# A change to a kernel

A Trainium2 kernel in raw Bass. Each change is traced through the code before it is run; then its result is given, and at the end why.

## The inputs

From the reference program:

~~~python
kernel_name = 'mk_decoder_postln_d2_seqx_r8_0d206c'
~~~

The reference program's inputs, by name, type and shape:

~~~text
x: float32 [2, 512, 128]
ctx_768: float32 [2, 32, 96]
mask_BxS2_bk0: bool [2, 32]
mask_BxS_bf1: bool [2, 512]
mask_BxS2_bf1: bool [2, 32]
L0_attn_W_in: float32 [512, 128]
L0_attn_conv_w: float32 [256, 1, 4]
L0_attn_conv_b: float32 [256]
L0_attn_W_gates: float32 [512, 256]
L0_attn_b_gates: float32 [512]
L0_attn_forget_base: float32 [256]
L0_attn_W_out: float32 [128, 256]
L0_attn_gamma1: float32 [128]
L0_attn_gamma2: float32 [128]
L0_attn_W_grow: float32 [512, 128]
L0_attn_W_shrink: float32 [128, 256]
L0_xattn_W_q: float32 [128, 512]
L0_xattn_W_k: float32 [96, 512]
L0_xattn_W_v: float32 [96, 512]
L0_xattn_W_o: float32 [512, 128]
L0_xattn_b_o: float32 [128]
L0_ffn_w_ln1: float32 [128]
L0_ffn_w_ln2: float32 [128]
L0_ffn_W_kvd: float32 [128, 32]
L0_ffn_W_qd: float32 [128, 32]
L0_ffn_W_ku: float32 [32, 64]
L0_ffn_W_qu: float32 [32, 64]
L0_ffn_W_vu: float32 [32, 128]
L0_ffn_W_ropeq: float32 [32, 64]
L0_ffn_W_ropek: float32 [128, 64]
L0_ffn_W_o: float32 [128, 128]
L0_ffn_Wg_s: float32 [128, 128]
L0_ffn_Wu_s: float32 [128, 128]
L0_ffn_Wd_s: float32 [128, 128]
L0_ffn_Wg_r: float32 [7, 128, 128]
L0_ffn_Wu_r: float32 [7, 128, 128]
L0_ffn_Wd_r: float32 [7, 128, 128]
L0_ffn_W_router: float32 [128, 7]
L0_ffn_routing_bias: float32 [7]
L1_attn_A: float32 [128, 16]
L1_attn_Wd: float32 [128, 128]
L1_attn_bd: float32 [128]
L1_attn_Wb: float32 [16, 128]
L1_attn_bb: float32 [16]
L1_attn_Wc: float32 [16, 128]
L1_attn_bc: float32 [16]
L1_xattn_Wq: float32 [128, 128]
L1_xattn_Wk: float32 [96, 128]
L1_xattn_Wv: float32 [96, 128]
L1_xattn_W_film_in: float32 [128, 256]
L1_xattn_b_film_in: float32 [256]
L1_xattn_W_film_out: float32 [128, 256]
L1_xattn_b_film_out: float32 [256]
L1_xattn_g_norm_in: float32 [128]
L1_xattn_b_norm_in: float32 [128]
L1_xattn_g_norm_out: float32 [128]
L1_xattn_b_norm_out: float32 [128]
L1_xattn_g_ffn: float32 [128]
L1_xattn_b_ffn: float32 [128]
L1_xattn_W1: float32 [128, 512]
L1_xattn_b1: float32 [512]
L1_xattn_W2: float32 [512, 128]
L1_xattn_b2: float32 [128]
L1_xattn_log_dt: float32 [128]
L1_xattn_A_re: float32 [128, 64]
L1_xattn_A_im: float32 [128, 64]
L1_xattn_C_re: float32 [128, 64]
L1_xattn_C_im: float32 [128, 64]
L1_xattn_D_skip: float32 [128]
L1_xattn_mod_gate: float32 []
L1_ffn_gate_w: float32 [8, 128]
L1_ffn_wg: float32 [8, 128, 176]
L1_ffn_wu: float32 [8, 128, 176]
L1_ffn_wd: float32 [8, 176, 128]
L1_ffn_swg: float32 [128, 352]
L1_ffn_swu: float32 [128, 352]
L1_ffn_swd: float32 [352, 128]
~~~

## The kernel

This version passes the check below. Parts that the changes do not touch are left out, as marked.

~~~python
import math
from contextlib import ExitStack
import concourse.bass as bass
import numpy as np
from concourse import mybir
F32 = mybir.dt.float32
BF16 = mybir.dt.bfloat16
U8 = mybir.dt.uint8
U32 = mybir.dt.uint32
ALU = mybir.AluOpType
ACT = mybir.ActivationFunctionType
X = mybir.AxisListType.X
B, T, D = 2, 512, 128
NT = T // 128
J = 32
CD = 96
H0, H1 = 8, 4
NH, HD = 16, 8
GH = 8
E0, E1 = 7, 8
U0 = E0 + 1
I1 = 176
R1 = E1 * I1
N1 = R1 + 2 * I1
UB1 = -(-N1 // 128)
RB1 = R1 // 128
NS = 16
PA, PB_ = 16, 32
NF = 512
NFB = NF // 128
BIG = 2.0 ** 100
TWO_PI = 6.2831845
ROUND = 1.5 * 2.0 ** 23
C6 = 6
KROWS = C6 * HD + 3
def _ln(t):
    return [f"{t}.sq", f"{t}.l", f"{t}.r"]
_U = list(range(U0))
_N = list(range(NS))
_K = list(range(UB1))
_HP = list(range(NH // 2))
_ATT_PE = [x for h in range(NH // 2) for x in
           [f"st{h}.X", f"st{h}.Y", f"st{h}.Z"] + ([f"vp{h - 1}"] if h else [])] + [f"vp{NH // 2 - 1}"]
STEPS = {
    "pe": [
# ... lines 46 to 50 left out
        "f1.ss", "rt", "wt", *[f"{n}{u}" for u in range(U0 + 1) for n in ("fg", "fu", "fw", "fd")
                               if not (u == 0 and n == "fd") and not (u == U0 and n != "fd")
                               and not (u == U0 - 1 and n == "fw")],
        "ln3.c", "ln3.v", "bc", "de", *[f"{n}{i}" for i in range(NS + 1) for n in ("bn", "cn", "yn")
                                        if not (i == 0 and n == "yn") and not (i == NS and n != "yn")],
        "ln4.c", "ln4.v", "xb.s", "xb.t", "fl0", "fl1", "fl2", "fl3", "lni.c", "lni.v", "xit",
        "inv", "lnf.c", "lnf.v", "w10", "w11", "w12", "w13", "w2", "lno.c", "lno.v", "ln5.c", "ln5.v",
        "rt1", "wt1", *[f"{n}{k}" for k in range(UB1 + 1) for n in ("eg", "eu", "ew", "ed")
                        if not (k == 0 and n == "ed") and not (k == UB1 and n != "ed")
                        and not (k >= RB1 and n == "ew")],
        "ln6.c", "ln6.v"],
    "act": [
# ... lines 63 to 66 left out
        "f1.sq", "f1.l", "f1.n", "f1.m", "f1.r", "rt", "wt", *[f"sl{u}" for u in _U], *_ln("ln3"),
        "bc", "ab", "ex", "sp", *[f"{n}{i}" for i in _N for n in ("aa", "bb")], *_ln("ln4"),
        "xb.e", "xb.a", "s0", "s1", "s2", "s3", *_ln("lni"), "lni.g", "xit", *_ln("lnf"), "lnf.g",
        "u0", "u1", "u2", "u3", *_ln("lno"), "lno.g", *_ln("ln5"), "rt1", "wt1", *[f"el{k}" for k in _K],
        *_ln("ln6")],
    "dve": [
# ... lines 73 to 78 left out
        "xf", "lg", "pd", "pr", "gt", "ge", "gx", "gm", "rk", "we", "ws", "wi", "wn", "wh", "wr", "wm", "wl",
        *[f"{n}{u}" for u in _U for n in ("hu", "hw") if not (u == U0 - 1 and n == "hw")], "s3", "X3",
        "bh", "br", "bm", "bs", "bl", "rl", *[f"{n}{i}" for i in _N for n in ("sc", "hc")], "s4", "X4",
        "xb.m", "xb.d", "xb.u", "xb.i", "xb.k", "xb.p", "lni.x", "sk", "fo", "fp", "xt",
        "lnf.x", "xt2", "lno.x", "s5", "X5",
        "mx", "ms", "su", "iv", "pr1", "gt1", "ge1", "gx1", "gm1", "rk1", "we1", "ws1", "wa1", "wi1", "wn1",
        "wh1", "wr1", "wm1", "wl1",
        *[f"{n}{k}" for k in _K for n in ("eu", "ew") if not (k >= RB1 and n == "ew")], "s6", "X6"],
    "pool": ["dl", "dx", *[f"by{i}" for i in _N], "lni.z", "xin"],
}
_HALF = (0, 1)
STEPS_W = {
    "pe": ["kv", "m0", "v0", "k1", "m1", "f0", "f1", *[f"kp{c}" for c in range(8)], "kt", "kf0", "kf1",
           *[f"xf{c}{i}" for c in _HALF for i in _HALF]],
    "act": ["fb.a", "fb.e", "fb.l", "kv0", "kv", "v0", "k1", "vr", "dt", "th", "sh", "sy",
            *[f"{n}{c}" for c in _HALF for n in ("eQ", "eP", "sQ", "s1", "s2")], *[f"kp{c}" for c in range(8)],
            "kl", "kf0", "kf1"],
    "dve": ["km", "kb0", "kb1", "tm", "m0a", "m0b", "m1", "VF0", "VF1", *[f"dc{i}" for i in range(1, 27)],
            *[f"{n}{c}" for c in _HALF for n in ("rr", "ii", "ri", "ir", "yr", "yi")]],
    "pool": ["va0", "va1", "fb.r", "fb.s", "fb.c", "bh", "bf", "bf1", "zr", "zi", "u",
             "u2", "ka", "kb", "kc", "kd", "ke", "kf",
             *[f"{n}{c}" for c in _HALF for n in ("tQ", "aQ", "tP", "aP", "kQ", "mQ", "gQ", "k1", "n1", "g1",
                                                   "k2", "n2", "g2", "Q", "T1", "T2", "U1", "U2", "P")]],
}
def layouts():
    groups = {
        "vec": [("g1", 1), ("g2", 1), ("cw", 8), ("cb", 2), ("bg", 4), ("fb", 2), ("bo", 1), ("wl1", 1), ("wl2", 1),
                ("A", NS), ("bd", 1), ("bBC", 1), ("gni", 1), ("bni", 1), ("gff", 1), ("bff", 1), ("gno", 1),
                ("bno", 1), ("b1", 4), ("b2", 1), ("bfi", 4), ("Ds", 1), ("mg", 1), ("eps", 1), ("q25", 1),
                ("one", 1), ("phq", 1), ("ph1", 1), ("ph2", 1), ("rb", NT * E0), ("tri0", E0 * E0),
                ("tri1", E1 * E1)],
        "hawk": [("Win", 512), ("Wga", 1024), ("Wou", 256), ("Wgr", 512), ("Wsh", 256)],
        "xa0": [("Wk", 512), ("Wv", 512), ("WqT", 512), ("Wo", 512), ("ctx", B * J)],
        "sq": [("Cm", 128), ("ones", 128), ("id", 128)],
        "mla": [("lat", 64), ("kx", 128), ("kr", 128), ("ks", 128), ("q", 128), ("qs", 128), ("v", 128), ("o", 128),
                ("COSk", T), ("SINk", T), ("COSq", T), ("SINq", T)],
        "moe0": [("g", 128 * U0), ("u", 128 * U0), ("d", 128 * U0), ("r", E0)],
        "late": [("Wd", 128), ("WBC", 96), ("WqT", 128), ("Wk", 128), ("Wv", 128), ("film", 512), ("W1", 512),
                 ("W2", 512), ("gate", E1)],
        "s4d": [("Are", 128), ("Aim", 128), ("Cre", 128), ("Cim", 128), ("ldt", 128), ("lb", PB_), ("la", PA)],
        "dft": [("F", NT * 2 * NF), ("G", 2 * NF // 128 * T)],
        "ffn1": [("g", 128 * UB1), ("u", 128 * UB1), ("d", 128 * UB1)],
        "bf": [("id", 128), ("mS", 128), ("mT", 128), ("one", 128)],
        "sel0": [("s", 128 * E0)],
        "selA": [("s", 128 * 2 * NS)],
        "sel1": [("s", 128 * RB1)],
    }
    out = {}
    for g, items in groups.items():
        at, d = 0, {}
        for name, n in items:
            d[name] = (at, n)
            at += n
        out[g] = (d, at)
    return out
BF_GROUPS = ("bf", "sel0", "selA", "sel1")
def build(nc, dram, out):
    lay = layouts()
    with ExitStack() as ctx:
        def sb(name, shape, dt=F32):
            return ctx.enter_context(nc.sbuf_tensor(name, shape, dt))
        lanes = (0, 1, "w")
        sems = {(e, l): ctx.enter_context(nc.semaphore(f"{e}_steps_{l}")) for e in STEPS for l in lanes}
        order = {(e, l): (STEPS_W if l == "w" else STEPS)[e] for e in STEPS for l in lanes}
        place = {k: {n: i + 1 for i, n in enumerate(v)} for k, v in order.items()}
        for k, v in order.items():
            assert len(place[k]) == len(v), k
        said = {k: 0 for k in order}
        def done(engine, lane, name):
            k = (engine, lane)
            assert place[k][name] == said[k] + 1, (k, name, "expected", order[k][said[k]])
            said[k] += 1
            return sems[k], 1
        def after(engine, lane, name):
            return sems[engine, lane], place[engine, lane][name]
        loads = {n: ctx.enter_context(nc.semaphore(f"load_{n}")) for n in
                 ["x0", "x1", "vec", "hawk", "xa0", "sq", "mla", "moe0", "late", "s4d", "dft", "ffn1", "bf", "sel0",
                  "selA", "sel1", "km", "kr", "tm"]}
        stack = {(w, b): ctx.enter_context(nc.semaphore(f"stack_{w}{b}")) for w in "kqm" for b in range(B)}
        kshuf = ctx.enter_context(nc.semaphore("kernel_rows_moved"))
        stored = ctx.enter_context(nc.semaphore("stored"))
        PS = ctx.enter_context(nc.psum_tensor("PS", [128, 8, T], F32))
        RA = sb("RA", [128, lay["hawk"][1] + lay["xa0"][1]])
        RR = sb("RR", [128, 16384])
        SL = 16
        AR = [sb(f"AR{b}", [128, SL, T]) for b in range(B)]
        def flat(b, i, j):
            return AR[b][:, i:j, :].rearrange("p a t -> p (a t)")
        tiles = {}
        for g, (d, n) in lay.items():
            if g == "hawk":
                tiles[g] = RA[:, 0:n]
            elif g == "xa0":
                tiles[g] = RA[:, lay["hawk"][1]:lay["hawk"][1] + n]
            elif g == "moe0":
                tiles[g] = RA[:, 0:n]
            elif g == "sel0":
                at = lay["moe0"][1] + 1
                tiles[g] = RA[:, at:at + n // 2].bitcast(BF16)
            elif g == "dft":
                tiles[g] = RR[:, 0:n]
            elif g == "ffn1":
                tiles[g] = RR[:, 8192:8192 + n]
            elif g == "selA":
                tiles[g] = RR[:, 13600:13600 + n // 2].bitcast(BF16)
            elif g == "sel1":
                tiles[g] = RR[:, 15648:15648 + n // 2].bitcast(BF16)
            elif g == "s4d":
                tiles[g] = flat(1, 14, 16)[:, 0:n]
            else:
                tiles[g] = sb(f"W_{g}", [128, n], BF16 if g in BF_GROUPS else F32)[:, :]
        def w(group, name, a=0, n=None):
            c, full = lay[group][0][name]
            return tiles[group][:, c + a:c + a + (full if n is None else n)]
        def vec(name, i=0):
            return w("vec", name, i, 1)
        Xin = [sb(f"x_in{b}", [128, T]) for b in range(B)]
        kmask_w, krow_w, tmask_w = (sb("kmask", [128, B * H0 * J // 4], U32), sb("krow", [1, B * (H0 + H1) * J // 4], U32),
                                    sb("tmask", [128, B * NT // 4], U32))
        kmask, krow, tmask = (m[:, :].bitcast(U8) for m in (kmask_w, krow_w, tmask_w))
        tmaskf = sb("tmaskf", [128, B * NT])
        krowb = sb("krowb", [1, B * (H0 + H1) * J], BF16)
        pre = flat(0, 11, 14)
        kmaskf, KTs, VTs, K1s, Vrep = (pre[:, 0:512], pre[:, 512:768], pre[:, 768:1024], pre[:, 1024:1088],
                                       pre[:, 1088:1344])
        M0 = sb("M0", [128, B, H0 * J])
        V0 = sb("V0", [128, B, 2, 128])
        M1 = sb("M1", [128, B, H1 * J])
        VF = sb("VF", [128, B, 512])
        small = sb("small", [128, 64])
        fcoef, bhalf, bfilm = small[:, 0:2], small[:, 2:6], small[:, 6:10]
        fb_r, fb_a, fb_e, fb_l = small[:, 10:12], small[:, 12:14], small[:, 14:16], small[:, 16:18]
        st = [sb(f"stats{b}", [128, 1024]) for b in range(B)]
        spb = [sb(f"parts{b}", [128, NT, 48], BF16) for b in range(B)]
        wT = [sb(f"wT{b}", [48, T], BF16) for b in range(B)]
        Vaug = [sb(f"Vaug{b}", [128, NT, NH, HD + 1]) for b in range(B)]
        KL = sb("KL", [128, NT, 128])
        Kf = sb("Kf", [128, 2, NFB, 128])
        QT = RR[:, 0:4096].rearrange("p (d l) -> p d l", l=PB_)
        PT = RR[:, 4096:6144].rearrange("p (d l) -> p d l", l=PA)
        Ksb = RR[0:PA, 6144:10240]
        Kdl = RR[:, 10240:10752]
        KV = [[RR[:, (2 * b + i) * 4096:(2 * b + i + 1) * 4096].bitcast(BF16).rearrange("p (h t) -> p h t", h=NH)
               for b in range(B)] for i in range(2)]
        Kst, Qst = KV
        P = [flat(s_, 11, 16) for s_ in range(2)]
        XT = flat(0, 11, 13).rearrange("p (j b d) -> p j b d", j=NT, b=B)
        Yf = flat(1, 11, 15).rearrange("p (c f n) -> p c f n", c=2, f=NFB)
        Zt = flat(0, 13, 15).rearrange("p (c n) -> p c n", c=2)
        def A(b, i):
            return AR[b][:, i, :]
        def S(b, c, n):
            return st[b][:, c:c + n]
        def dct(i):
            return flat(1, 11, 14)[:, 128 * i:128 * i + 128]
        def tb(name):
            at, l = {"tQ": (6144, PB_), "gQ": (8192, PB_), "eQ": (10240, PB_),
                     "tP": (12288, PA), "g1": (13312, PA), "g2": (14336, PA), "eP": (15360, PA)}[name]
            return RR[:, at:at + 64 * l].rearrange("p (d l) -> p d l", l=l)
        def bank(i):
            return PS[:, i, :]
        def own(b, i):
            return PS[:, 4 * b + i, :]
        def grid(ap, k):
            return ap.rearrange("p (a k) -> p a k", k=k)
        def over(ap, shape, at):
            return ap.unsqueeze(at).to_broadcast(shape)
        half = [[flat(b, 8, 11)[:, 256 * i:256 * i + 256].bitcast(BF16) for i in range(6)] for b in range(B)]
        KP = [half[b][0:3] for b in range(B)]
        QP = [half[b][3:6] for b in range(B)]
        block = ctx.enter_context(nc.Block())
        @block.sync
        def _(sp):
            def load(name, dst, src=None):
                sp.dma_start(dst, dram[name] if src is None else src).then_inc(loads[name], 16)
            load("x0", Xin[0][:, :], dram["x"][:, 0:T])
            load("vec", tiles["vec"])
            load("sq", tiles["sq"])
            load("hawk", tiles["hawk"])
            load("x1", Xin[1][:, :], dram["x"][:, T:2 * T])
            load("s4d", tiles["s4d"])
            load("km", kmask_w[:, :])
            load("kr", krow_w[:, :])
            load("tm", tmask_w[:, :])
            load("xa0", tiles["xa0"])
            load("late", tiles["late"])
            load("bf", tiles["bf"])
            load("mla", tiles["mla"])
            def parts(which, b):
                dst, hi, mid, lo, rows = {
                    "k": (Kst[b], KP[b][0], KP[b][1], KP[b][2], "hmhlhm"),
                    "q": (Qst[b], QP[b][0], QP[b][1], QP[b][2], "hhmhlm")}[which]
                for c, part in enumerate(rows):
                    src = {"h": hi, "m": mid, "l": lo}[part]
                    sp.dma_start(dst[c * HD:(c + 1) * HD, :, :], src).then_inc(stack[which, b], 16)
            sp.wait_ge(*after("act", "w", "kp7"))
            for a in range(PA):
                sp.dma_start(Kdl[:, PB_ * a:PB_ * a + PB_], Ksb[a:a + 1, :].rearrange("p (d l) -> p d l", l=PB_))\
                    .then_inc(kshuf, 16)
            for b in range(B):
                sp.wait_ge(*after("pe", "w", "kt"))
                if b == 0:
                    for q in range(B):
                        sp.dma_start(Kst[q][C6 * HD:KROWS, :, :], dram["ones"].rearrange("p (h t) -> p h t", h=NH))\
                            .then_inc(stack["k", q], 16)
                sp.wait_ge(*after("dve", b, "kl"))
                parts("k", b)
                sp.wait_ge(*after("dve", b, "ql"))
                parts("q", b)
            for b in range(B):
                sp.wait_ge(*after("pe", b, "xa.o"))
            load("moe0", tiles["moe0"])
            load("sel0", tiles["sel0"])
            for b in range(B):
                sp.wait_ge(*after("act", b, "nmt"))
                sp.dma_start(Qst[b][C6 * HD:KROWS, :, :], wT[b][:, :]).then_inc(stack["m", b], 16)
            for b in range(B):
                sp.wait_ge(*after("pe", b, f"st{NH // 2 - 1}.Z"))
            load("selA", tiles["selA"])
            load("dft", tiles["dft"])
            load("ffn1", tiles["ffn1"])
            load("sel1", tiles["sel1"])
            for b in range(B):
                sp.wait_ge(*after("dve", b, "X6"))
                sp.dma_start(out[:, b * T:(b + 1) * T], Xin[b][:, :]).then_inc(stored, 16)
            sp.wait_ge(stored, 16 * B)
        @block.tensor
        def _(pe):
            mm, tr = nc.tensor.matmul, nc.tensor.transpose
            def layernorm(b, t, ready, i=0):
                pe.wait_ge(*ready)
                mm(own(b, i), w("sq", "Cm"), A(b, 0), start=True, stop=True).then_inc(*done("pe", b, f"{t}.c"))
                pe.wait_ge(*after("act", b, f"{t}.sq"))
                mm(own(b, i + 1), w("sq", "ones"), A(b, 1), start=True, stop=True).then_inc(*done("pe", b, f"{t}.v"))
            def squares(b, t, i):
                pe.wait_ge(*after("act", b, f"{t}.sq"))
                mm(own(b, i), w("sq", "ones"), A(b, 1), start=True, stop=True).then_inc(*done("pe", b, f"{t}.ss"))
            pe.wait_ge(loads["xa0"], 16)
            ctxT = w("xa0", "ctx")
# ... lines 318 to 349 left out
            for h in range(H1):
                p0 = 32 * h
                last = mm(bank(1 + h)[:, 0:64] if h < 3 else bank(7)[:, 0:64],
                          w("late", "WqT")[p0:p0 + 32, :], K1s[p0:p0 + 32, :], start=True, stop=True)
            last.then_inc(*done("pe", "w", "m1"))
# ... lines 355 to 396 left out
            for b in range(B):
                layernorm(b, "ln1", after("dve", b, "s1"), 1)
            pe.wait_ge(loads["bf"], 16)
            pe.wait_ge(*after("dve", "w", "kb1"))
            for b in range(B):
                pe.wait_ge(*after("dve", b, "X1"))
                for p in range(2):
                    for i in range(2):
                        c = own(b, p)[:, 256 * i:256 * i + 256]
                        mm(c, Xin[b][:, 128 * (2 * p + i):128 * (2 * p + i) + 128], M0[:, b, :], start=True, stop=False)
                        last = mm(c, w("bf", "one")[0:1, :], krowb[:, 256 * b:256 * b + 256], start=False, stop=True)
                    last.then_inc(*done("pe", b, f"xa.s{p}"))
            for b in range(B):
                for p in range(2):
                    pe.wait_ge(*after("dve", b, f"xa.p{p}"))
                    for g in range(2):
                        for i in range(2):
                            tt = 128 * (2 * p + i)
                            last = tr(own(b, 2 + g)[:, tt:tt + 128],
                                      A(b, 2 + p)[:, 256 * i + 128 * g:256 * i + 128 * g + 128], w("sq", "id"))
                    last.then_inc(*done("pe", b, f"xa.t{p}"))
            for b in range(B):
# ... lines 419 to 434 left out
            for j in range(NT):
                last = tr(bank(0)[:, 128 * j:128 * j + 128], Kdl[:, 128 * j:128 * j + 128], w("sq", "id"))
            last.then_inc(*done("pe", "w", "kt"))
            pe.wait_ge(loads["mla"], 16)
# ... lines 439 to 459 left out
            def max_unit(b, pair, u):
# ... lines 461 to 465 left out
                segs = {"A": [(hs[0], 3, 0)], "B": [(hs[0], 2, 0), (hs[0], 0, 384)],
                        "C": [(hs[1], 3, 0)], "D": [(hs[1], 2, 0), (hs[1], 0, 384)],
                        "E": [(hs[0], 1, 0), (hs[1], 1, 256)]}[u]
                rows = C6 * HD
                for h, qt, c in segs:
                    n_ = 128 * (qt + 1)
                    mm(ring[:, c:c + n_], Qst[b][0:rows, h, 128 * qt:128 * qt + 128], Kst[b][0:rows, h, 0:n_],
                       start=True, stop=False)
                    last = mm(ring[:, c + n_ - 128:c + n_], w("bf", "id"), w("bf", "mS"), start=False, stop=True)
                last.then_inc(*done("pe", b, f"mx{pair}.{u}"))
            def score_unit(b, pair, u):
# ... lines 477 to 483 left out
                for h, kb, c in segs:
                    n_ = T - 128 * kb
                    o = bank(first + c // T)[:, c % T:c % T + n_]
                    mm(o, Kst[b][0:KROWS, h, 128 * kb:128 * kb + 128], Qst[b][0:KROWS, h, 128 * kb:T],
                       start=True, stop=False)
                    last = mm(o[:, 0:128], w("bf", "id"), w("bf", "mT"), start=False, stop=True)
                last.then_inc(*done("pe", b, f"st{pair}.{u}"))
            def values(b, pair):
# ... lines 492 to 499 left out
                for i in range(2):
                    h = 2 * pair + i
                    for qt in range(NT):
                        for kb in range(qt + 1):
                            col = (2048 + 256 * i if kb == 2 else 1024 * i + base[kb][0]) + 128 * (qt - kb)
                            c = (qt * GH + h % GH) * (HD + 1)
                            last = mm(bank(7)[:, c:c + HD + 1], P[pair % 2][:, col:col + 128], Vaug[b][:, kb, h, :],
                                      start=(kb == 0), stop=(kb == qt))
                last.then_inc(*done("pe", b, f"vp{pair}"))
            def minus_max(b):
                pe.wait_ge(*after("dve", b, "nl"))
                for i in range(NT):
                    last = tr(bank(0).bitcast(BF16)[0:48, 128 * i:128 * i + 128], spb[b][:, i, :], w("bf", "id"))
                last.then_inc(*done("pe", b, "nmt"))
            def attention_out(b):
                for g in range(NH // GH):
                    pe.wait_ge(*after("dve", b, f"y{g}"))
                for i in range(NT):
                    last = tr(bank(0)[:, 128 * i:128 * i + 128], A(b, 4)[:, 128 * i:128 * i + 128], w("sq", "id"))
                last.then_inc(*done("pe", b, "yt"))
                pe.wait_ge(*after("act", b, "yt"))
                mm(bank(1), w("mla", "o"), A(b, 5), start=True, stop=True).then_inc(*done("pe", b, "mo"))
# ... lines 522 to 560 left out
            attention_out(1)
            def route(b, r, group, name, n, i):
                for t in range(NT):
                    last = mm(own(b, i)[:, n * t:n * t + n], A(b, 2)[:, 128 * t:128 * t + 128], w(group, name),
                              start=True, stop=True)
                last.then_inc(*done("pe", b, r))
            def turn_weights(b, name, ready, n, i):
                pe.wait_ge(*ready)
                for t in range(NT):
                    last = tr(own(b, i).bitcast(BF16)[0:n, 128 * t:128 * t + 128], spb[b][:, t, 0:n], w("bf", "id"))
                last.then_inc(*done("pe", b, name))
            pe.wait_ge(loads["moe0"], 16)
            pe.wait_ge(loads["sel0"], 16)
            pe.wait_ge(*after("dve", 1, "x2a"))
            for b in range(B):
# ... lines 576 to 579 left out
            for b in range(B):
                turn_weights(b, "wt", after("dve", b, "wl"), 3 * E0, 2)
            def unit(b, k, last_k, routed, group, sel, rows, x, n):
                g, u, ww, d = n
                if k <= last_k:
# ... lines 585 to 608 left out
            for b in range(B):
                layernorm(b, "ln3", after("dve", b, "s3"), 0)
            pe.wait_ge(loads["selA"], 16)
            for b in range(B):
                pe.wait_ge(*after("dve", b, "X3"))
# ... lines 614 to 640 left out
            def forward(o, c, f, rhs):
                for j in range(NT):
                    last = mm(o, w("dft", "F", 1024 * j + 512 * c + 128 * f, 128), rhs(j), start=(j == 0),
                              stop=(j == NT - 1))
                return last
# ... lines 646 to 666 left out
            for b in range(B):
                pe.wait_ge(*after("act", b, "s1"))
                mm(own(b, 0), w("sq", "Cm"), Xin[b][:, :], start=True, stop=True).then_inc(*done("pe", b, "lni.c"))
                pe.wait_ge(*after("act", b, "lni.sq"))
                mm(own(b, 1), w("sq", "ones"), A(b, 1), start=True, stop=True).then_inc(*done("pe", b, "lni.v"))
            for b in range(B):
                pe.wait_ge(*after("pool", b, "xin"))
# ... lines 674 to 719 left out
            pe.wait_ge(loads["ffn1"], 16)
            pe.wait_ge(loads["sel1"], 16)
            for b in range(B):
                pe.wait_ge(*after("act", b, "wt1"))
# ... lines 724 to 729 left out
        def _(act):
            def f(out_, in_, func, step, bias=0.0, scale=1.0):
                nc.scalar.activation(out_, in_, func, bias=bias, scale=scale).then_inc(*done("act", *step))
            def inverse_deviation(b, t, src, stat):
                act.wait_ge(*after("pe", b, f"{t}.c"))
                f(A(b, 1), src, ACT.Square, (b, f"{t}.sq"))
                act.wait_ge(*after("pe", b, f"{t}.v"))
                f(A(b, 7), stat, ACT.Ln, (b, f"{t}.l"), scale=1.0 / D, bias=vec("eps"))
                act.wait_ge(*after("act", b, f"{t}.l"))
                f(A(b, 7), A(b, 7), ACT.Exp, (b, f"{t}.r"), scale=-0.5)
            def layernorm(t, i=0):
                for b in range(B):
                    inverse_deviation(b, t, own(b, i), own(b, i + 1))
            def root_mean_square(t, i, bias=None):
                for b in range(B):
                    act.wait_ge(*after("pe", b, f"{t}.ss"))
# ... lines 746 to 862 left out
            def parts_of_max(b):
                act.wait_ge(*after("pe", b, "nmt"))
                f(wT[b][0:48, :], bank(0).bitcast(BF16)[0:48, 0:T], ACT.Copy, (b, "nmt"))
            def probabilities(b, pair):
                s_ = pair % 2
                for u, (b0, n, c) in {"X": (2, 2, 0), "Y": (4, 2, 1024), "Z": (6, 1, 2048)}.items():
                    act.wait_ge(*after("pe", b, f"st{pair}.{u}"))
                    if u == "X":
                        if pair >= 2:
                            act.wait_ge(*after("pe", b, f"vp{pair - 2}"))
                        elif b:
                            act.wait_ge(*after("pe", 0, f"vp{NH // 2 - 2 + pair}"))
                    f(P[s_][:, c:c + n * T], PS[:, b0:b0 + n, :].rearrange("p a t -> p (a t)"), ACT.Exp,
                      (b, f"st{pair}.{u}"))
# ... lines 877 to 881 left out
            def attention_out(b):
                act.wait_ge(*after("pe", b, "yt"))
                f(A(b, 5), bank(0), ACT.Copy, (b, "yt"))
# ... lines 885 to 934 left out
            for b in range(B):
                for o, to in enumerate((4, 5, 6, 8)):
                    act.wait_ge(*after("pe", b, f"fl{o}"))
                    f(A(b, to), own(b, o), ACT.Identity, (b, f"s{o}"), bias=bfilm[:, o:o + 1])
            def affine(b, t, src, dst, g, off):
                act.wait_ge(*after("dve", b, f"{t}.x"))
                f(A(b, dst), A(b, src), ACT.Identity, (b, f"{t}.g"), scale=vec(g), bias=vec(off))
# ... lines 942 to 973 left out
        def _(dve):
            def tt(out_, a, b_, op, step):
                nc.vector.tensor_tensor(out_, a, b_, op).then_inc(*done("dve", *step))
            def ts(out_, a, s1, s2, op0, op1, step):
                nc.vector.tensor_scalar(out_, a, s1, s2, op0, op1).then_inc(*done("dve", *step))
            def stt(out_, a, s1, b_, op0, op1, step):
                nc.vector.scalar_tensor_tensor(out_, a, s1, b_, op0, op1).then_inc(*done("dve", *step))
            def red(out_, a, op, step):
                nc.vector.tensor_reduce(out_, a, X, op).then_inc(*done("dve", *step))
            def inv(out_, a, step):
                nc.vector.reciprocal(out_, a).then_inc(*done("dve", *step))
            def mine(lane, name):
                dve.wait_ge(*after("dve", lane, name))
            def normed(b, t, name, i, x=None):
                dve.wait_ge(*after("act", b, f"{t}.r"))
                tt(Xin[b][:, :], own(b, i), A(b, 7), ALU.mult, (b, name))
# ... lines 990 to 1080 left out
            def coef(op, *a):
                n[0] += 1
                op(*a, ("w", f"dc{n[0]}"))
                mine("w", f"dc{n[0]}")
# ... lines 1085 to 1149 left out
            def split_max(b):
                mine(b, f"mx{NH // 2 - 1}.E")
                m = S(b, 64, NT * NH).rearrange("p (t h) -> p t h", h=NH)
                res = S(b, 128, NT * NH).rearrange("p (t h) -> p t h", h=NH)
                hi, mid, lo = (spb[b][:, :, NH * c:NH * c + NH] for c in range(3))
                ts(hi, m, -1.0, None, ALU.mult, ALU.bypass, (b, "nh"))
                mine(b, "nh")
                stt(res, m, -1.0, hi, ALU.mult, ALU.subtract, (b, "nr"))
                mine(b, "nr")
                nc.vector.tensor_copy(mid, res).then_inc(*done("dve", b, "nm"))
                mine(b, "nm")
                tt(lo, res, mid, ALU.subtract, (b, "nl"))
            def attended(b, g):
                dve.wait_ge(*after("pe", b, f"vp{(g + 1) * GH // 2 - 1}"))
                o = bank(7)[:, 0:NT * GH * (HD + 1)].rearrange("p (k e) -> p k e", e=HD + 1)
                r_ = S(b, 192 + 32 * g, 32)
                inv(r_.unsqueeze(2), o[:, :, HD:HD + 1], (b, f"ri{g}"))
                mine(b, f"ri{g}")
                y = A(b, 4).rearrange("p (t g h d) -> p g t h d", t=NT, g=NH // GH, d=HD)[:, g]
                tt(y, o[:, :, 0:HD].rearrange("p (t h) d -> p t h d", t=NT),
                   r_.rearrange("p (t h) -> p t h", t=NT).unsqueeze(3).to_broadcast([128, NT, GH, HD]),
                   ALU.mult, (b, f"y{g}"))
            def attention_out(b):
                dve.wait_ge(*after("pe", b, "mo"))
                tt(A(b, 3), bank(1), Xin[b][:, :], ALU.add, (b, "x2a"))
                mine(b, "x2a")
                tt(A(b, 9), A(b, 3), Xin[b][:, :], ALU.add, (b, "x2x"))
# ... lines 1177 to 1227 left out
            def experts(blocks, routed, s, up, hid, wide, u):
                for k in range(blocks):
                    for b in range(B):
                        dve.wait_ge(*after("act", b, f"{s}{k}"))
                        dve.wait_ge(*after("pe", b, f"{up}{k}"))
                        if k >= 2:
                            dve.wait_ge(*after("pe", b, f"{wide[0]}d{k - 1}"))
                        tt(A(b, 6 + k % 2), own(b, 1), A(b, 4 + k % 2), ALU.mult, (b, f"{hid}{k}"))
                        if k < routed:
                            dve.wait_ge(*after("pe", b, f"{wide}{k}"))
                            mine(b, f"{hid}{k}")
                            tt(A(b, 6 + k % 2), own(b, 2), A(b, 6 + k % 2), ALU.mult, (b, f"{u}{k}"))
# ... lines 1240 to 1258 left out
            for b in range(B):
                def wide(i, n_=T):
                    return A(b, i)[0:96, 0:n_]
# ... lines 1262 to 1274 left out
                ts(A(b, 8), own(b, 1), vec("bd"), 0.0, ALU.add, ALU.max, (b, "rl"))
            for i in range(NS):
                for b in range(B):
                    dve.wait_ge(*after("act", b, f"aa{i}"))
# ... lines 1279 to 1286 left out
            for b in range(B):
                dve.wait_ge(*after("pe", b, f"yn{NS}"))
                tt(A(b, 0), own(b, 2), Xin[b][:, :], ALU.add, (b, "s4"))
            for b in range(B):
# ... lines 1291 to 1310 left out
            for h in range(2):
                Kh = [Kf[:, c, 2 * h:2 * h + 2, :].unsqueeze(2).to_broadcast([128, 2, B, 128]) for c in range(2)]
                Xh = [bank(4 * h + 2 * c).rearrange("p (f b d) -> p f b d", f=2, b=B) for c in range(2)]
                Y = [Yf[:, c, 2 * h:2 * h + 2, :] for c in range(2)]
                Y4 = [y.rearrange("p f (b d) -> p f b d", b=B) for y in Y]
                Z4 = [Zt[:, c, :].rearrange("p (f b d) -> p f b d", f=2, b=B) for c in range(2)]
                Z = [Zt[:, c, :].rearrange("p (f n) -> p f n", f=2) for c in range(2)]
# ... lines 1318 to 1343 left out
            for b in range(B):
                dve.wait_ge(*after("pe", b, "w2"))
                stt(A(b, 0), own(b, 0), vec("b2"), A(b, 0), ALU.add, ALU.add, (b, "xt2"))
            for b in range(B):
                dve.wait_ge(*after("act", b, "lno.r"))
# ... lines 1349 to 1354 left out
            for b in range(B):
                dve.wait_ge(*after("pe", b, "rt1"))
                lg = grid(own(b, 0)[:, 0:NT * E1], E1)
                red(S(b, 0, NT), lg, ALU.max, (b, "mx"))
                mine(b, "mx")
                tt(grid(S(b, 256, 32), E1), lg, over(S(b, 0, NT), [128, NT, E1], 2), ALU.subtract, (b, "ms"))
            for b in range(B):
                dve.wait_ge(*after("act", b, "rt1"))
                red(S(b, 4, NT), grid(S(b, 288, 32), E1), ALU.add, (b, "su"))
                mine(b, "su")
                inv(S(b, 4, NT), S(b, 4, NT), (b, "iv"))
                mine(b, "iv")
                tt(grid(S(b, 288, 32), E1), grid(S(b, 288, 32), E1), over(S(b, 4, NT), [128, NT, E1], 2), ALU.mult,
                   (b, "pr1"))
                mine(b, "pr1")
                pick(b, S(b, 288, 32), E1, "tri1", "1", True)
            experts(UB1, RB1, "el", "eu", "eu", "ew", "ew")
            for b in range(B):
# ... lines 1373 to 1377 left out
        def _(pool):
            def tt(out_, a, b_, op, step):
                nc.gpsimd.tensor_tensor(out_, a, b_, op).then_inc(*done("pool", *step))
            def ts(out_, a, s1, s2, op0, op1, step):
                nc.gpsimd.tensor_scalar(out_, a, s1, s2, op0, op1).then_inc(*done("pool", *step))
            def mine(lane, name):
                pool.wait_ge(*after("pool", lane, name))
            for b in range(B):
                nc.gpsimd.memset(Vaug[b][:, :, :, :], 1.0).then_inc(*done("pool", "w", f"va{b}"))
            pool.wait_ge(loads["vec"], 16)
            ts(fb_r, w("vec", "fb"), 0.0, None, ALU.max, ALU.bypass, ("w", "fb.r"))
            pool.wait_ge(*after("act", "w", "fb.l"))
            mine("w", "fb.r")
            tt(fb_r, fb_r, fb_l, ALU.add, ("w", "fb.s"))
            mine("w", "fb.s")
            ts(fcoef, fb_r, -4.0, None, ALU.mult, ALU.bypass, ("w", "fb.c"))
            ts(bhalf, w("vec", "bg"), 0.5, None, ALU.mult, ALU.bypass, ("w", "bh"))
            ts(bfilm, w("vec", "bfi"), vec("mg"), None, ALU.mult, ALU.bypass, ("w", "bf"))
            mine("w", "bf")
            scales = bfilm.rearrange("p (a two) -> p two a", two=2)[:, 0]
            ts(scales, scales, 1.0, None, ALU.add, ALU.bypass, ("w", "bf1"))
            pool.wait_ge(loads["s4d"], 16)
            pool.wait_ge(*after("act", "w", "dt"))
            tt(dct(1), w("s4d", "Are"), dct(0), ALU.mult, ("w", "zr"))
            tt(dct(2), w("s4d", "Aim"), dct(0), ALU.mult, ("w", "zi"))
            mine("w", "zi")
            ts(dct(4), dct(2), 1.0 / (2.0 * math.pi), None, ALU.mult, ALU.bypass, ("w", "u"))
            mine("w", "u")
            ts(dct(5), dct(4), 0.5, None, ALU.mult, ALU.bypass, ("w", "u2"))
            mine("w", "u2")
            ts(dct(6), dct(5), ROUND, None, ALU.add, ALU.bypass, ("w", "ka"))
            mine("w", "ka")
            ts(dct(6), dct(6), ROUND, None, ALU.subtract, ALU.bypass, ("w", "kb"))
            mine("w", "kb")
            tt(dct(5), dct(5), dct(6), ALU.subtract, ("w", "kc"))
            ts(dct(7), dct(4), ROUND, None, ALU.add, ALU.bypass, ("w", "kd"))
            mine("w", "kd")
            ts(dct(7), dct(7), ROUND, None, ALU.subtract, ALU.bypass, ("w", "ke"))
            mine("w", "ke")
            tt(dct(7), dct(4), dct(7), ALU.subtract, ("w", "kf"))
            for c in _HALF:
                d = slice(64 * c, 64 * c + 64)
                def spread(i, l):
                    return dct(i)[:, d].unsqueeze(2).to_broadcast([128, 64, l])
                def lags(name, l):
                    return w("s4d", name).unsqueeze(1).to_broadcast([128, 64, l])
# ... lines 1424 to 1429 left out
                mine("w", f"tQ{c}")
                ts(tb("tQ"), tb("tQ"), vec("phq"), None, ALU.add, ALU.bypass, ("w", f"kQ{c}"))
                mine("w", f"kQ{c}")
                ts(tb("gQ"), tb("tQ"), ROUND, ROUND, ALU.add, ALU.subtract, ("w", f"mQ{c}"))
                mine("w", f"mQ{c}")
                tt(tb("gQ"), tb("tQ"), tb("gQ"), ALU.subtract, ("w", f"gQ{c}"))
                ts(tb("g1"), tb("tP"), vec("ph1"), None, ALU.add, ALU.bypass, ("w", f"k1{c}"))
                mine("w", f"k1{c}")
                ts(tb("g2"), tb("g1"), ROUND, ROUND, ALU.add, ALU.subtract, ("w", f"n1{c}"))
                mine("w", f"n1{c}")
                tt(tb("g1"), tb("g1"), tb("g2"), ALU.subtract, ("w", f"g1{c}"))
                mine("w", f"g1{c}")
                ts(tb("g2"), tb("tP"), vec("ph2"), None, ALU.add, ALU.bypass, ("w", f"k2{c}"))
                mine("w", f"k2{c}")
                ts(tb("tP"), tb("g2"), ROUND, ROUND, ALU.add, ALU.subtract, ("w", f"n2{c}"))
                mine("w", f"n2{c}")
                tt(tb("g2"), tb("g2"), tb("tP"), ALU.subtract, ("w", f"g2{c}"))
                pool.wait_ge(*after("act", "w", f"sQ{c}"))
                tt(QT[:, d, :], tb("gQ"), tb("eQ"), ALU.mult, ("w", f"Q{c}"))
                pool.wait_ge(*after("act", "w", f"s2{c}"))
                tt(tb("g1"), tb("g1"), tb("eP"), ALU.mult, ("w", f"T1{c}"))
                tt(tb("g2"), tb("g2"), tb("eP"), ALU.mult, ("w", f"T2{c}"))
                mine("w", f"T2{c}")
                pool.wait_ge(*after("dve", "w", "dc26"))
                tt(tb("g1"), tb("g1"), spread(8, PA), ALU.mult, ("w", f"U1{c}"))
                tt(tb("g2"), tb("g2"), spread(5, PA), ALU.mult, ("w", f"U2{c}"))
                mine("w", f"U2{c}")
                tt(PT[:, d, :], tb("g1"), tb("g2"), ALU.add, ("w", f"P{c}"))
            for b in range(B):
                pool.wait_ge(*after("act", b, "sp"))
                pool.wait_ge(*after("dve", b, "rl"))
                tt(A(b, 8), A(b, 8), A(b, 7), ALU.add, (b, "dl"))
                mine(b, "dl")
                tt(A(b, 7), A(b, 8), Xin[b][:, :], ALU.mult, (b, "dx"))
            for i in range(NS):
                for b in range(B):
                    pool.wait_ge(*after("act", b, f"bb{i}"))
                    if i == 0:
                        mine(b, "dx")
                    tt(A(b, 4 + i % 2), A(b, 4 + i % 2), A(b, 7), ALU.mult, (b, f"by{i}"))
            for b in range(B):
                pool.wait_ge(*after("act", b, "lni.g"))
                tt(A(b, 10), A(b, 10), A(b, 4), ALU.mult, (b, "lni.z"))
                mine(b, "lni.z")
                tt(A(b, 2), A(b, 10), A(b, 5), ALU.add, (b, "xin"))
        for k, v in order.items():
            assert said[k] == len(v), (k, v[said[k]])
def lay_out(i):
    import ml_dtypes
    f4, b2 = np.float32, ml_dtypes.bfloat16
    lay = layouts()
    a = {k: np.asarray(v) for k, v in i.items()}
    def pack(group, parts):
        d, n = lay[group]
        dt = b2 if group in BF_GROUPS else f4
        out = np.zeros((128, n), dt)
        assert set(parts) == set(d), (group, set(parts) ^ set(d))
        for name, v in parts.items():
            c, m = d[name]
            r0, v = v if isinstance(v, tuple) else (0, v)
            v = np.asarray(v).reshape(v.shape[0], -1)
            assert v.shape[1] == m and v.dtype == dt, (group, name, v.shape, m, v.dtype)
            out[r0:r0 + v.shape[0], c:c + m] = v
        return out
    def cols(v):
        return v.reshape(-1, 128).T
    def rows(v):
        return v.reshape(-1, 128, v.shape[1]).transpose(1, 0, 2).reshape(128, -1)
    def full(v, n=1):
        return np.broadcast_to(np.asarray(v, f4).reshape(1, -1), (128, n)).astype(f4)
    def halves(x, y):
        return np.repeat(np.array([x, y], f4), 64)[:, None]
    def tri(e):
        return full(np.tril(np.ones((e, e), f4), -1), e * e)
    bbc = np.concatenate([a["L1_attn_bb"], a["L1_attn_bc"]])
    wbc = np.concatenate([a["L1_attn_Wb"], a["L1_attn_Wc"]]).T
    out = {"x": a["x"].reshape(B * T, D).T}
    out["vec"] = pack("vec", {
        "g1": cols(a["L0_attn_gamma1"]), "g2": cols(a["L0_attn_gamma2"]),
        "cw": a["L0_attn_conv_w"].reshape(2, 128, 4).transpose(1, 0, 2), "cb": cols(a["L0_attn_conv_b"]),
        "bg": cols(a["L0_attn_b_gates"]), "fb": cols(a["L0_attn_forget_base"]), "bo": cols(a["L0_xattn_b_o"]),
        "wl1": cols(a["L0_ffn_w_ln1"]), "wl2": cols(a["L0_ffn_w_ln2"]), "A": a["L1_attn_A"],
        "bd": cols(a["L1_attn_bd"]), "bBC": np.tile(bbc, 3)[:, None], "gni": cols(a["L1_xattn_g_norm_in"]),
        "bni": cols(a["L1_xattn_b_norm_in"]), "gff": cols(a["L1_xattn_g_ffn"]), "bff": cols(a["L1_xattn_b_ffn"]),
        "gno": cols(a["L1_xattn_g_norm_out"]), "bno": cols(a["L1_xattn_b_norm_out"]), "b1": cols(a["L1_xattn_b1"]),
        "b2": cols(a["L1_xattn_b2"]),
        "bfi": cols(np.concatenate([a["L1_xattn_b_film_in"], a["L1_xattn_b_film_out"]])),
        "Ds": cols(a["L1_xattn_D_skip"]), "mg": full(a["L1_xattn_mod_gate"]), "eps": full(1e-5),
        "q25": full(0.25 * (1.0 + 1e-6)), "one": full(1.0), "phq": halves(0.25, 0.0), "ph1": halves(0.25, 0.5),
        "ph2": halves(0.5, 0.75),
        "rb": full(np.tile(a["L0_ffn_routing_bias"], NT), NT * E0), "tri0": tri(E0), "tri1": tri(E1)})
    out["hawk"] = pack("hawk", {
        "Win": a["L0_attn_W_in"].T, "Wga": rows(a["L0_attn_W_gates"].T), "Wou": rows(a["L0_attn_W_out"].T),
        "Wgr": a["L0_attn_W_grow"].T, "Wsh": rows(a["L0_attn_W_shrink"].T)})
    out["xa0"] = pack("xa0", {
        "Wk": a["L0_xattn_W_k"], "Wv": a["L0_xattn_W_v"], "WqT": rows(a["L0_xattn_W_q"].T),
        "Wo": rows(a["L0_xattn_W_o"]), "ctx": a["ctx_768"].reshape(B * J, CD).T})
    eye = np.eye(128, dtype=f4)
    out["sq"] = pack("sq", {"Cm": eye - f4(1 / 128), "ones": np.ones((128, 128), f4), "id": eye})
    half = HD // 2
    kv, q, kx, kr, ks = (np.zeros((r_, 128), f4) for r_ in (32, 32, 32, 128, 128))
    qs = np.zeros((32, 128), f4)
    turned = [(d + half // 2) % half for d in range(half)]
    for d in range(half):
# ... lines 1534 to 1540 left out
        qs[:, r0:r0 + NH] = a["L0_ffn_W_ropeq"][:, swap]
    freq = (1.0 / 10000.0 ** (np.arange(0, half, 2, dtype=f4) / half)).astype(f4)
    angle = (np.arange(T, dtype=f4)[:, None] * freq[None, :]).astype(f4).astype(np.float64)
    cos, sin = np.ones((128, T)), np.zeros((128, T))
    for d in range(half):
        r0 = NH * (half + d)
        cos[r0:r0 + NH] = np.cos(angle[:, d % 2])
        sin[r0:r0 + NH] = np.sin(angle[:, d % 2]) * (-1 if d < half // 2 else 1)
    sc = HD ** -0.5
    out["mla"] = pack("mla", {
        "lat": np.concatenate([a["L0_ffn_W_kvd"], a["L0_ffn_W_qd"]], 1), "kx": kx, "kr": kr, "ks": ks,
        "q": (32, q), "qs": (32, qs), "v": a["L0_ffn_W_vu"], "o": a["L0_ffn_W_o"],
        "COSk": cos.astype(f4), "SINk": sin.astype(f4), "COSq": (cos * sc).astype(f4),
        "SINq": (sin * sc).astype(f4)})
    def experts(shared, routed):
        return np.concatenate([routed.transpose(1, 0, 2).reshape(128, -1), shared], 1)
    out["moe0"] = pack("moe0", {
        "g": experts(a["L0_ffn_Wg_s"], a["L0_ffn_Wg_r"]), "u": experts(a["L0_ffn_Wu_s"], a["L0_ffn_Wu_r"]),
        "d": rows(np.concatenate([a["L0_ffn_Wd_r"].reshape(-1, 128), a["L0_ffn_Wd_s"]])),
        "r": a["L0_ffn_W_router"]})
    out["late"] = pack("late", {
        "Wd": a["L1_attn_Wd"].T, "WBC": np.tile(wbc, (1, 3)), "WqT": a["L1_xattn_Wq"].T, "Wk": a["L1_xattn_Wk"],
        "Wv": a["L1_xattn_Wv"], "film": np.concatenate([a["L1_xattn_W_film_in"], a["L1_xattn_W_film_out"]], 1),
        "W1": a["L1_xattn_W1"], "W2": rows(a["L1_xattn_W2"]), "gate": a["L1_ffn_gate_w"].T})
    twice = {k: np.tile(a[f"L1_xattn_{v}"].T, (2, 1)) for k, v in
             (("Are", "A_re"), ("Aim", "A_im"), ("Cre", "C_re"), ("Cim", "C_im"))}
    out["s4d"] = pack("s4d", {**twice, "ldt": full(a["L1_xattn_log_dt"], 128), "lb": full(np.arange(PB_), PB_),
                              "la": full(np.arange(PA) * PB_, PA)})
    theta = 2 * np.pi * np.outer(np.arange(T), np.arange(NF) + 0.5) / (2 * T)
    F = np.concatenate([np.cos(theta), -np.sin(theta)], 1).astype(f4)
    G = (np.concatenate([np.cos(theta.T), -np.sin(theta.T)]) * (2 * 2 / (2 * T))).astype(f4)
    out["dft"] = pack("dft", {"F": rows(F), "G": rows(G)})
    def padded(v, axis):
        z = np.zeros([128 * UB1 - N1 if k == axis else n for k, n in enumerate(v.shape)], f4)
        return np.concatenate([v, z], axis)
    out["ffn1"] = pack("ffn1", {
        "g": padded(experts(a["L1_ffn_swg"], a["L1_ffn_wg"]), 1), "u": padded(experts(a["L1_ffn_swu"], a["L1_ffn_wu"]), 1),
        "d": rows(padded(np.concatenate([a["L1_ffn_wd"].reshape(-1, 128), a["L1_ffn_swd"]]), 0))})
    k = np.arange(128)
    low = np.where(k[:, None] < k[None, :], -BIG, 0.0)
    out["bf"] = pack("bf", {"id": eye.astype(b2), "mS": low.astype(b2), "mT": low.T.astype(b2),
                            "one": np.ones((128, 128), b2)})
    out["sel0"] = pack("sel0", {"s": np.tile(np.repeat(np.eye(E0), 128, 1), (3, 1)).astype(b2)})
    out["selA"] = pack("selA", {"s": np.tile(np.repeat(np.eye(2 * NS), 128, 1), (3, 1)).astype(b2)})
    out["sel1"] = pack("sel1", {"s": np.tile(np.repeat(np.eye(E1), I1, 1), (3, 1)).astype(b2)})
    out["ones"] = np.ones((KROWS - C6 * HD, NH * T), b2)
    def heads(m, h):
        return np.repeat(m.reshape(B, 1, J), h, 1).reshape(1, -1)
    m0, m1 = (a[f"mask_BxS2_{s}"].view(np.uint8) for s in ("bk0", "bf1"))
    out["km"] = np.repeat(heads(m0, H0), 128, 0)
    out["kr"] = np.concatenate([heads(m0, H0), heads(m1, H1)], 1)
    out["tm"] = a["mask_BxS_bf1"].view(np.uint8).reshape(B * NT, 128).T
    out = {k: np.ascontiguousarray(v) for k, v in out.items()}
    for k in ("km", "kr", "tm"):
        out[k] = out[k].view(np.uint32)
    return out
def kernel(**inputs):
    import concourse.bacc as bacc
    from concourse.bass_utils import run_bass_kernel_spmd as run
    arrays = lay_out(inputs)
    nc = bacc.Bacc("TRN2", target_bir_lowering=False, num_devices=1)
    dram = {n: nc.dram_tensor(f"in_{n}", v.shape, mybir.dt.from_np(v.dtype), kind="ExternalInput").ap()
            for n, v in arrays.items()}
    out = nc.dram_tensor("out", (D, B * T), F32, kind="ExternalOutput").ap()
    build(nc, dram, out)
    r = run(nc, [{f"in_{n}": v for n, v in arrays.items()}], core_ids=[0])
    return np.ascontiguousarray(r.results[0]["out"].T).reshape(B, T, D)
~~~

## The check

Each version is built for the chip and then run in the instruction-level simulator with its race detector on. The run must end, and the outputs must be finite and agree with the reference within bounds. A version can fail by a data race, a semaphore race, a deadlock, NaN or inf, wrong values, a read of memory that it has not written, or a refusal by the build. The simulator fills memory that was never written with NaN and refuses most reads of bytes that still belong to an earlier tile.

## Change 1, to the kernel above

~~~diff
--- before.py
+++ after.py
@@ -186,7 +186,10 @@
             elif g == "s4d":
                 tiles[g] = flat(1, 14, 16)[:, 0:n]
             else:
-                tiles[g] = sb(f"W_{g}", [128, n], BF16 if g in BF_GROUPS else F32)[:, :]
+                half_width = 2 if g in BF_GROUPS else 1
+                tiles[g] = sb(f"W_{g}", [128, n // half_width])[:, :]
+                if g in BF_GROUPS:
+                    tiles[g] = tiles[g].bitcast(BF16)
         def w(group, name, a=0, n=None):
             c, full = lay[group][0][name]
             return tiles[group][:, c + a:c + a + (full if n is None else n)]
@@ -250,6 +253,7 @@
         @block.sync
         def _(sp):
             def load(name, dst, src=None):
+                dst = dst.bitcast(F32) if name in BF_GROUPS else dst
                 sp.dma_start(dst, dram[name] if src is None else src).then_inc(loads[name], 16)
             load("x0", Xin[0][:, :], dram["x"][:, 0:T])
             load("vec", tiles["vec"])
@@ -279,7 +283,7 @@
                 sp.wait_ge(*after("pe", "w", "kt"))
                 if b == 0:
                     for q in range(B):
-                        sp.dma_start(Kst[q][C6 * HD:KROWS, :, :], dram["ones"].rearrange("p (h t) -> p h t", h=NH))\
+                        sp.dma_start(RR[C6 * HD:KROWS, 4096 * q:4096 * q + 4096], dram["ones"])\
                             .then_inc(stack["k", q], 16)
                 sp.wait_ge(*after("dve", b, "kl"))
                 parts("k", b)
@@ -1475,22 +1479,22 @@
         for k, v in order.items():
             assert said[k] == len(v), (k, v[said[k]])
 def lay_out(i):
-    import ml_dtypes
-    f4, b2 = np.float32, ml_dtypes.bfloat16
+    f4 = np.float32
     lay = layouts()
     a = {k: np.asarray(v) for k, v in i.items()}
+    def bf16_words(table):
+        return (np.ascontiguousarray(table, f4).view(np.uint32) >> 16).astype(np.uint16).view(f4)
     def pack(group, parts):
         d, n = lay[group]
-        dt = b2 if group in BF_GROUPS else f4
-        out = np.zeros((128, n), dt)
+        out = np.zeros((128, n), f4)
         assert set(parts) == set(d), (group, set(parts) ^ set(d))
         for name, v in parts.items():
             c, m = d[name]
             r0, v = v if isinstance(v, tuple) else (0, v)
             v = np.asarray(v).reshape(v.shape[0], -1)
-            assert v.shape[1] == m and v.dtype == dt, (group, name, v.shape, m, v.dtype)
+            assert v.shape[1] == m and v.dtype == f4, (group, name, v.shape, m, v.dtype)
             out[r0:r0 + v.shape[0], c:c + m] = v
-        return out
+        return bf16_words(out) if group in BF_GROUPS else out
     def cols(v):
         return v.reshape(-1, 128).T
     def rows(v):
@@ -1577,13 +1581,13 @@
         "g": padded(experts(a["L1_ffn_swg"], a["L1_ffn_wg"]), 1), "u": padded(experts(a["L1_ffn_swu"], a["L1_ffn_wu"]), 1),
         "d": rows(padded(np.concatenate([a["L1_ffn_wd"].reshape(-1, 128), a["L1_ffn_swd"]]), 0))})
     k = np.arange(128)
-    low = np.where(k[:, None] < k[None, :], -BIG, 0.0)
-    out["bf"] = pack("bf", {"id": eye.astype(b2), "mS": low.astype(b2), "mT": low.T.astype(b2),
-                            "one": np.ones((128, 128), b2)})
-    out["sel0"] = pack("sel0", {"s": np.tile(np.repeat(np.eye(E0), 128, 1), (3, 1)).astype(b2)})
-    out["selA"] = pack("selA", {"s": np.tile(np.repeat(np.eye(2 * NS), 128, 1), (3, 1)).astype(b2)})
-    out["sel1"] = pack("sel1", {"s": np.tile(np.repeat(np.eye(E1), I1, 1), (3, 1)).astype(b2)})
-    out["ones"] = np.ones((KROWS - C6 * HD, NH * T), b2)
+    low = np.where(k[:, None] < k[None, :], -BIG, 0.0).astype(f4)
+    out["bf"] = pack("bf", {"id": eye, "mS": low, "mT": low.T,
+                            "one": np.ones((128, 128), f4)})
+    out["sel0"] = pack("sel0", {"s": np.tile(np.repeat(np.eye(E0, dtype=f4), 128, 1), (3, 1))})
+    out["selA"] = pack("selA", {"s": np.tile(np.repeat(np.eye(2 * NS, dtype=f4), 128, 1), (3, 1))})
+    out["sel1"] = pack("sel1", {"s": np.tile(np.repeat(np.eye(E1, dtype=f4), I1, 1), (3, 1))})
+    out["ones"] = bf16_words(np.ones((KROWS - C6 * HD, NH * T)))
     def heads(m, h):
         return np.repeat(m.reshape(B, 1, J), h, 1).reshape(1, -1)
     m0, m1 = (a[f"mask_BxS2_{s}"].view(np.uint8) for s in ("bk0", "bf1"))
~~~

### Trace

1. Hunks in order.
 - `tiles[g]` for `bf`, the only BF16 group reaching the `else`, becomes an F32 tensor of half width, bitcast to BF16.
 - `load` bitcasts `dst` back to F32 for `bf`, `sel0`, `selA`, `sel1`.
 - The ones DMA now writes `RR[C6 * HD:KROWS, 4096 * q:4096 * q + 4096]` instead of `Kst[q][C6 * HD:KROWS, :, :]`. It still increments `stack["k", q]` by 16.
 - `lay_out` gains `bf16_words`, and `pack` builds F32 and returns words for BF16 groups.
 - The tables are built in f4, and `out["ones"]` is packed into words.

2. Host packing. Does taking the top 16 bits keep the values? Entries are 1.0 (0x3f800000), 0 and -2^100 (0xf1800000), and all have zero low halves. Truncation is exact. The `uint16` array is (128, n), and `.view(f4)` halves the last axis, with the first element in the low half, which is the order of the old bf16 bytes. Widths are `bf` 512, `sel0` 896, `selA` 4096 and `sel1` 128*11 = 1408. All are even, giving 256, 448, 2048 and 704 words.

3. The assertion `v.dtype == f4`: `eye` is f4, `low` is cast with `.astype(f4)`, and the three `np.eye` calls carry `dtype=f4`. `np.repeat` and `np.tile` keep the dtype. `sel1` has 8*176 = 1408 columns, equal to 128*`RB1`. The `sel` tables have 21, 96 and 24 rows, and `pack` places them at row 0. No packed word has an all-ones exponent as F32: 0x3f803f80 and 0xf180f180 are finite. This closes.

4. Device side of the tables. `W_bf` is [128, 256] F32, the same 1024 bytes per partition as before. The bitcast gives 512 BF16 columns, so `w("bf", "one")` at 384 to 511 stays inside. `load` turns this back to 256 F32 columns against a DRAM tensor of (128, 256). `sel0` starts at word 3079 + 1 = 3080 of `RA`, and the round trip returns 448 words. Both DMA sides are F32, so there is no cast, which an SP-issued DMA could not do. Matmul operands remain BF16. This closes.

5. The ones source. `np.ones((3, 8192))` goes through `ascontiguousarray(table, f4)` and becomes (3, 4096) F32. The destination is rows 48 to 50 by 4096 words. The shapes match and each word holds two bf16 ones.

6. The ones destination. Is `RR[..., 4096*q : 4096*q+4096]` the memory of `Kst[q]`? The definition is `RR[:, (2 * b + i) * 4096:(2 * b + i + 1) * 4096]` inside `for b in range(B)] for i in range(2)]`, and `Kst, Qst = KV`. With i = 0 for K:
 - `Kst[0]` = words 0 to 4095
 - `Qst[0]` = words 4096 to 8191
 - `Kst[1]` = words 8192 to 12287
 - `Qst[1]` = words 12288 to 16383
 For q = 0 the DMA writes 0 to 4095, which is right. For q = 1 it writes 4096 to 8191, which is `Qst[0]`. The stride should have matched 2*b, so rows 48 to 50 of `Kst[1]` receive no ones.

7. Does another line fill those rows? `parts("k", 1)` writes `dst[c * HD:(c + 1) * HD, :, :]` for c = 0 to 5, hence rows 0 to 47. The `m` DMA writes `Qst[b][C6 * HD:KROWS, :, :]`, not K. The `selA`, `dft`, `ffn1` and `sel1` loads come after both `st7.Z`. No printed line fills them.

8. Who reads them? The printed score matmul takes `Kst[b][0:KROWS, h, ...]` against `Qst[b][0:KROWS, h, 128 * kb:T]`. Rows 48 to 50 of K should be ones, multiplying the three parts of the negated maximum. For b = 1 they hold older bytes. The hidden part of `score_unit` gives segments and waits, which do not change that operand. The semaphore count is intact: 16 + 6*16 = 112 on `stack["k", 1]`, so no hang arises.

9. What are the older bytes? Words 8192 to 10239 are `tb("gQ")`, written over all partitions by Pool (`tt(tb("gQ"), ...)`). Words 10240 to 12287 are `tb("eQ")`, whose first 512 are later `Kdl`, filled over 128 partitions. They are therefore written memory, within the one tensor `RR`, and no never-written read follows. They are FP32 values read as BF16. The high halves are ordinary numbers. The low halves are mantissa bits, so their BF16 exponent field is close to arbitrary.

10. Follow the numbers. Three rows of 4096 words give 12288 low halves. Roughly one in 256 has exponent 255, so some tens of inf or NaN are expected, and many others have magnitudes such as 2^60. These are multiplied by parts of the negated maximum and added to scores. `probabilities` applies `ACT.Exp` to them. NaN passes through, and a large positive score gives inf. `attended` takes the reciprocal of the sum and multiplies: with an inf sum this is 0 * inf = NaN. `y`, `mo` and `x2a` of batch 1 carry it onward. Zero products cannot hide it, since NaN or inf against zero is NaN too.

11. Batch 0: does the stray write harm `Qst[0]` rows 48 to 50? The `m` DMA for b = 0 overwrites them later, after `nmt`. Its order against the q = 1 ones DMA would need a wait from which that DMA's completion follows, such as one on `stack["k", 1]`, before that. SP has none on `stack["k", 1]`, and the Trainium skill's DMA page says two DMAs on one queue are not ordered without a completion wait. The PE waits are in omitted lines, some in `max_unit`, so this write-after-write race is possible but not established. Earlier users of words 4096 to 8191 (`PT`, `tb("tQ")`, `Ksb`) come before `kt`, which SP waits for.

12. Weighing. The missing ones in `Kst[1]` are certain on every schedule, and their contents make non-finite values far more likely than merely wrong finite ones. The possible race on `Qst[0]` rows 48 to 50 ranks second, because its deciding waits are omitted. The forecast is a failure by NaN or inf in the attention of batch 1.

Verdict before the run: it produces NaN or inf (chance of passing: 2 in 100).

### Result

The version produced NaN or inf.

~~~text
NonfiniteError: unnamed has 128 nonfinite elements, 0.78125%
~~~

## Trying a fix

Step 6 found this fault. The 128 nonfinite elements are 0.78125% of 16384, a 128 by 128 operand; one bad key row of a `kb == 3` score block likely fits, though no tensor is named. The ones need `Kst[q]`'s start, `8192 * q`.

~~~diff
--- before.py
+++ after.py
@@ -284,5 +284,5 @@
                 if b == 0:
                     for q in range(B):
-                        sp.dma_start(RR[C6 * HD:KROWS, 4096 * q:4096 * q + 4096], dram["ones"])\
+                        sp.dma_start(RR[C6 * HD:KROWS, 8192 * q:8192 * q + 4096], dram["ones"])\
                             .then_inc(stack["k", q], 16)
                 sp.wait_ge(*after("dve", b, "kl"))
~~~

For q = 0 and 1 the DMA now covers words 0 to 4095 and 8192 to 12287, exactly rows 48 to 50 of `Kst[0]` and `Kst[1]`, as before the change. The stray write into `Qst[0]` disappears, and counts and waits stay the same. The 3 by 4096 shapes match. The remaining risk is a fault in the later packed tables `selA` and `sel1`, whose widths and bit order look right. Chance of passing: 95 in 100.

The patched version passed the check.

The pass confirms that the start word of the ones DMA was the fault. The patch cures it and gives up nothing: the F32 tables, their word packing and every wait stay. It does not show which operand the message counted. The `kb == 3` block is a guess, since the lines of `score_unit` that set its segments are left out. The patched version was not run on a chip.

## Why change 1 failed

The rule comes from `KV`: `(2 * b + i) * 4096` alternates K and Q regions, so two K regions start 8192 words apart. Before the change the view `Kst[q][C6 * HD:KROWS, :, :]` carried that start by itself.

A chip would be harmed too: batch 1 would multiply the negated maximum by scratch instead of ones, by the same addresses. Its exact values there are not run.

The trace in hindsight. Step 6 decided it, by setting the base of each K and Q region against the new slice, and steps 7 to 10 carried it to a non-finite score. Their counts hold: 16 + 6*16 = 112, and 12288 low halves, of which about 48 would have exponent 255 if the bits were random.

The failing run bears out the estimate of steps 9 and 10 that the leftover bytes give non-finite values. Step 11 left open an unordered write to rows 48 to 50 of `Qst[0]`, resting on left-out waits. The patched version lacks that write, since its q = 1 write no longer touches `Qst[0]`.

The pass also bears out steps 2 to 5, which closed the packing, widths and shapes.

To carry over. When a DMA destination changes from a named view to raw columns of its backing tensor, compute the start of every view from its definition. With K and Q regions interleaved per batch, the stride between two K regions is twice one region's width.
